# A change to a kernel

A Trainium2 kernel in raw Bass. Each change is traced through the code before it is run; then its result is given, and at the end why.

## The inputs

From the reference program:

~~~python
kernel_name = 'mk_hybrid_d1_jaxref_r8_4f3e2b'
~~~

The reference program's inputs, by name, type and shape:

~~~text
L0_attn_a_x: float32 [2, 1024, 128]
L0_attn_a_Wq1: float32 [128, 128]
L0_attn_a_Wq2: float32 [128, 128]
L0_attn_a_Wk1: float32 [128, 128]
L0_attn_a_Wk2: float32 [128, 128]
L0_attn_a_Wv: float32 [128, 256]
L0_attn_a_Wc: float32 [256, 128]
L0_attn_a_lq1: float32 [16, 8]
L0_attn_a_lk1: float32 [16, 8]
L0_attn_a_lq2: float32 [16, 8]
L0_attn_a_lk2: float32 [16, 8]
L0_attn_b_Wq: float32 [128, 1024]
L0_attn_b_Wk: float32 [128, 1024]
L0_attn_b_Wv: float32 [128, 1024]
L0_attn_b_Wo: float32 [1024, 128]
L0_attn_b_Wa: float32 [128, 16]
L0_attn_b_ba: float32 [16]
L0_ffn_router_w: float32 [8, 128]
L0_ffn_w_gate: float32 [8, 128, 512]
L0_ffn_w_up: float32 [8, 128, 512]
L0_ffn_w_down: float32 [8, 512, 128]
~~~

## The kernel

This version passes the check below. Parts that the changes do not touch are left out, as marked.

~~~python
import math
from contextlib import ExitStack
import concourse.bass as bass
from concourse import mybir
F32 = mybir.dt.float32
BF16 = mybir.dt.bfloat16
U32 = mybir.dt.uint32
ALU = mybir.AluOpType
ACT = mybir.ActivationFunctionType
AX = mybir.AxisListType
P = 128
LAMBDA_INIT = 0.8 - 0.6 * math.exp(-0.3 * (2 - 1))
# ... lines 13 to 47 left out
def diff_attention(nc, X, W3, ident, identb, io, router_w, scratch, norm, route, load_next):
    NB, NTOK, D, H, HS = 2, 1024, 128, 16, 8
    NT = NB * NTOK // P
    KB = NTOK // P
    G = NB * H // 2
# ... lines 53 to 61 left out
    with ExitStack() as ctx:
        def sb(name, shape, dt=F32):
            return ctx.enter_context(nc.sbuf_tensor(name, shape, dt))
# ... lines 65 to 87 left out
        lam, lsum, lexp = sb("lam", [P, H]), sb("a_ls", [P, 2, H]), sb("a_le", [P, 2, H])
# ... lines 89 to 105 left out
        with ExitStack() as c2:
            def sb2(name, shape, dt=F32):
                return c2.enter_context(nc.sbuf_tensor("a_" + name, shape, dt))
# ... lines 109 to 112 left out
            ve, rstd = (sb2(n, [P, NT]) for n in ("ve", "rstd"))
            RWL, centre, WCT = sb2("RWL", [P, E]), sb2("centre", [P, P]), sb2("WCT", [P, 2 * P])
            WV, wv_mean = sb2("WV", [P, 2 * P]), sb2("wv_mean", [P, H])
            LQ, lp = sb2("LQ", [P, 4, H, HS]), sb2("lp", [P, 2, H, HS])
# ... lines 117 to 125 left out
            wv_centred, v_done, v_taken = map(s2, ("wv_centred", "v_done", "v_taken"))
# ... lines 127 to 136 left out
            rows = [(qk, h, c) for c in range(2) for h in range(2) for qk in range(2)]
            with nc.Block() as block:
# ... lines 139 to 150 left out
                def _(pool):
# ... lines 152 to 154 left out
                    nc.gpsimd.tensor_scalar(centre[:], ident[:], -1.0 / D, None, ALU.add).then_inc(centre_set, 1)
# ... lines 156 to 168 left out
                    for n, (qk, h, c) in enumerate(rows):
# ... lines 170 to 174 left out
                def _(pe):
                    def turn_x(q):
                        if q >= 2:
                            pe.wait_ge(xt_copied, q - 1)
                        for t in range(4 * q, 4 * q + 4):
                            pe.wait_ge(xn_ready, t + 1)
                            last = nc.tensor.transpose(tp[:, q % 2, (t % 4) * P:(t % 4 + 1) * P], XN[:, t, :], ident[:])
# ... lines 182 to 186 left out
                    for k in range(2):
                        last = nc.tensor.transpose(pv[:, 1, k * P:(k + 1) * P], WCX[:, k, 0:P], ident[:])
# ... lines 189 to 198 left out
                    for n, (qk, h, c) in enumerate(rows):
# ... lines 200 to 210 left out
                        nc.tensor.matmul(pv[:, n % 2, 0:2 * P], XNT[:, n * P:(n + 1) * P], WVC, start=True, stop=True)\
                          .then_inc(v_done, 1)
# ... lines 213 to 216 left out
                    for n in range(len(rows), NT):
# ... lines 218 to 221 left out
                def _(act):
# ... lines 223 to 228 left out
                    def deviation(b):
                        act.wait_ge(ln_var, b + 1)
                        nc.scalar.activation(sdev[:, BT * b:BT * b + BT], ve[:, BT * b:BT * b + BT], ACT.Sqrt)\
# ... lines 232 to 247 left out
                    for n in range(len(rows) + 1):
                        if n < len(rows):
# ... lines 250 to 254 left out
                        if n:
# ... lines 256 to 258 left out
                            nc.scalar.activation(second[:, (n - 1) % 3], rest[:, (n - 1) % 3], ACT.Copy,
                                                 scale=factor[:, rows[n - 1][0], 1:2]).then_inc(second_ready, 1)
                        if n in (4, 6):
                            turned_copy(n // 2)
                        if n:
                            act.wait_ge(v_done, n)
# ... lines 265 to 267 left out
                def _(dve):
# ... lines 269 to 280 left out
                    def reciprocal(b):
                        dve.wait_ge(ln_sd, b + 1)
                        chain.link(nc.vector.reciprocal(rstd[:, BT * b:BT * b + BT], sdev[:, BT * b:BT * b + BT]))
                    def normalise(q):
                        for t in range(4 * q, 4 * q + 4):
                            nc.vector.tensor_scalar(XN[:, t, :], X[:, t, :], mv[:, t, 0:1], rstd[:, t:t + 1],
                                                    ALU.subtract, ALU.mult).then_inc(xn_ready, 1)
                    def row(n):
# ... lines 289 to 291 left out
                        nc.vector.scalar_tensor_tensor(out=rest[:, n % 3], in0=first[:, n % 3],
                                                       scalar=factor[:, rows[n][0], 0:1], in1=pp[:, n % 3, :],
# ... lines 294 to 312 left out
                    heads = WV[:].rearrange("p (h v) -> p h v", h=H)
                    chain.link(nc.vector.reduce_sum(wv_mean[:], heads, AX.X))
                    chain.link(nc.vector.tensor_scalar(wv_mean[:], wv_mean[:], 1.0 / 16, None, ALU.mult))
                    nc.vector.tensor_tensor(WVC.rearrange("p (h v) -> p h v", h=H), heads,
                                            wv_mean[:].unsqueeze(2).to_broadcast([P, H, 16]), ALU.subtract)\
# ... lines 318 to 338 left out
        with ExitStack() as c2:
# ... lines 340 to 349 left out
            def sb2(name, shape, dt=F32):
                return c2.enter_context(nc.sbuf_tensor(name, shape, dt))
# ... lines 352 to 360 left out
            TP = [S1[:, t].rearrange("p a f -> p (a f)") for t in range(2)]
# ... lines 362 to 430 left out
            with nc.Block() as block:
# ... lines 432 to 463 left out
                def _(pe):
                    def max_slot(n):
# ... lines 466 to 469 left out
                        if kind == "turn":
                            pe.wait_ge(m_part, g + 1)
                            nc.tensor.transpose(S1[0:U * KB, b, 0, 0:P], mxc[:], ident[:]).then_inc(s1_done, 1)
# ... lines 473 to 514 left out
                    def value_step(g, n, part):
# ... lines 516 to 522 left out
                        for i, kb, shift, col, end in spans:
                            mid = min(max(col + cut - done, col), end)
                            done += end - col
                            if mid > col:
                                parts[0].append((i, kb, shift, col, mid))
                            if end > mid:
                                parts[1].append((i, kb, shift, mid, end))
# ... lines 530 to 540 left out
                        for m, (i, kb, shift, col, end) in enumerate(parts[part]):
                            last = m == len(parts[part]) - 1 and (part == 1 or not parts[1])
                            for u in range(U):
                                slot = ((g * N2 + i) * U + u) % NPB
                                ins = nc.tensor.matmul(PV[32 * u:32 * u + 32, shift + col:shift + end],
# ... lines 546 to 549 left out
                    def turn(t):
# ... lines 551 to 557 left out
                        for hp in range(8):
                            last = nc.tensor.transpose(TP[t % 2][:, hp * P:(hp + 1) * P],
                                                       OT[:, b * 8 + hp, qb * P:(qb + 1) * P], ident[:])
                        last.then_inc(tp_done, 1)
                    def turn_back(p):
# ... lines 563 to 570 left out
                        rows = yn[:, p % 2].rearrange("p t h v -> p (t h v)")
                        for j in range(4):
                            last = nc.tensor.transpose(YT[p % 2][:, j * P:(j + 1) * P], rows[:, j * P:(j + 1) * P], ident[:])
# ... lines 574 to 647 left out
                def _(act):
# ... lines 649 to 654 left out
                    nc.scalar.activation(lexp[:], lsum[:], ACT.Exp).then_inc(lexp_ready, 1)
# ... lines 656 to 676 left out
                    for n in range(G * N2):
                        g, i = divmod(n, N2)
                        for u in range(U):
# ... lines 680 to 691 left out
                            nc.scalar.activation(PB[:, j % NPB, :], S2[:, j % 3, :], ACT.Exp, scale=SC).then_inc(exp_done, 1)
                    def deviation(lo, hi):
                        act.wait_ge(var_ready, hi)
                        nc.scalar.activation(sd[:, lo:hi], var[:, lo:hi], ACT.Sqrt, scale=1.0 / 16, bias=eps[:])\
# ... lines 696 to 770 left out
                def _(dve):
# ... lines 772 to 841 left out
                    def divide(t):
                        b = t % 2
                        sums = TP[b].rearrange("p (k h a v) -> p k h a v", k=8, h=2, a=2)
                        dve.wait_ge(tp_done, t + 1)
                        chain.link(nc.vector.reciprocal(rd[:, b], sums[:, :, :, :, 16]))
                        chain.link(nc.vector.tensor_tensor(rd[:, b, :, :, 1], rd[:, b, :, :, 1], lam_b, ALU.mult))
                        for a, out in ((1, y2[:, b]), (0, y[:, t])):
                            last = nc.vector.tensor_tensor(out, sums[:, :, :, a, 0:16],
# ... lines 850 to 918 left out
    NT = 16
# ... lines 920 to 928 left out
def moe(nc, tag, X, W3, ident, scratch, norm, route, statistics_done, deviations_done, experts_loaded, loads, store=None, follow=None):
    E, FF, NT, SLOTS = Router.E, Router.FF, Router.NT, Router.SLOTS
    FK = FF // P
    NTOK, ROWS = NT * P, 2 * NT * P
    NQ, TQ = 4, 4
    XD, YD = scratch["xn"], scratch["yd"]
# ... lines 935 to 938 left out
    with ExitStack() as ctx:
        def sb(name, shape, dt=F32):
            return ctx.enter_context(nc.sbuf_tensor(f"{tag}_{name}", shape, dt))
        def ps(name, shape):
            return ctx.enter_context(nc.psum_tensor(f"{tag}_{name}", shape, F32))
        def sems(names):
            return [nc.alloc_semaphore(f"{tag}_{name}") for name in names.split()]
        stats, mv, sd, rstd, shift = norm["stats"], norm["mv"], norm["sd"], sb("rstd", [P, NT]), sb("shift", [P, NT])
# ... lines 947 to 953 left out
        far, far_exp, far_sum = (sb(k, [P, NT]) for k in ("far", "far_exp", "far_sum"))
        unread = sb("unread", [P, 2])
# ... lines 956 to 985 left out
        def quarter(q):
            return slice(TQ * q, TQ * q + TQ)
        def results_in(eng, k):
            for b in range(YB):
                eng.wait_ge(ys_stored[b], 16 * len(range(b, SLOTS, YB)))
            rows = YD[k * NTOK:(k + 1) * NTOK, :].rearrange("(p t) d -> p t d", t=NT)
            for q in range(NQ):
                eng.dma_start(GB[:, q, k], rows[:, quarter(q), :]).then_inc(gathered[q][k], 16)
        with nc.Block() as block:
            @block.sync
            def _(sp):
                for q in range(NQ):
                    sp.wait_ge(xn_ready, TQ * q + TQ)
                    sp.dma_start(XD[q * TQ * P:(q + 1) * TQ * P, :].rearrange("(t p) d -> p t d", p=P), XN[:, quarter(q), :])\
# ... lines 1000 to 1044 left out
            def _(pe):
# ... lines 1046 to 1062 left out
                def x_turn(s):
# ... lines 1064 to 1066 left out
                    nc.tensor.transpose(XT[:, 0:P], xs[:, s % XB], ident[:]).then_inc(xt_done, 1)
                def up(s):
                    pe.wait_ge(w_copied, s + 1)
                    pe.wait_ge(xt_copied, s + 1)
                    for k, H, done in ((0, GP, g_done), (1, UP, u_done)):
                        for j in range(FK):
                            last = nc.tensor.matmul(H[:, s % 2, j * P:(j + 1) * P], wgu[:, s % 2, k, j * P:(j + 1) * P],
# ... lines 1074 to 1095 left out
                def output_weights():
                    WOX = follow["WOX"]
                    pe.wait_ge(follow["first_loaded"], 16 * 3)
                    for c in range(2):
                        for j in range(4):
                            last = nc.tensor.transpose(UP[:, c, j * P:(j + 1) * P], WOX[:, 4 * c + j, 0:P], ident[:])
# ... lines 1102 to 1108 left out
                def unread_products(count):
                    for _ in range(count):
                        nc.tensor.transpose(UP[:, 1, 0:P], ident[:], ident[:])
                if follow is not None:
                    output_weights()
                    unread_products(26)
            @block.scalar
            def _(act):
                if statistics_done < NT:
                    act.wait_ge(var_ready, 1)
                nc.scalar.activation(sd[:, deviations_done:], mv[:, deviations_done:, 1], ACT.Sqrt, bias=norm["eps"][:])\
                  .then_inc(sd_ready, 1)
                act.wait_ge(shift_ready, 1)
                for t in range(NT):
                    nc.scalar.activation(XN[:, t, :], X[:, t, :], ACT.Identity, scale=rstd[:, t:t + 1],
                                         bias=shift[:, t:t + 1]).then_inc(xn_ready, 1)
                act.wait_ge(far_ready, 1)
                nc.scalar.activation(far_exp[:], far[:], ACT.Exp).then_inc(far_exp_ready, 1)
                act.wait_ge(far_exp_ready, 1)
                nc.scalar.activation(unread[:, 0:1], far_exp[:, 0:1], ACT.Silu)
# ... lines 1129 to 1141 left out
                act.wait_ge(experts_loaded, loads)
                act.wait_ge(etab_ready, 1)
                w_copy(0)
                x_copy(0)
                w_copy(1)
                for s in range(SLOTS):
                    if s + 1 < SLOTS:
                        x_copy(s + 1)
                    silu(s)
                    if s + 2 < SLOTS:
                        w_copy(s + 2)
                def weigh(q):
                    act.wait_ge(gathered[q][1], 16)
                    for t in range(TQ):
                        nc.scalar.activation(GB[:, q, 1, t], GB[:, q, 1, t], ACT.Copy,
                                             scale=wts[:, 1, TQ * q + t:TQ * q + t + 1]).then_inc(weighted, 1)
                if follow is None:
                    results_in(act, 1)
# ... lines 1160 to 1170 stand in the diff
            def _(dve):
                chain = Chain(dve, step_done)
                if statistics_done < NT:
                    for t in range(statistics_done, NT):
                        last = nc.vector.bn_stats(stats[:, t], X[:, t])
                    chain.link(last)
                    for t in range(NT):
                        last = nc.vector.bn_aggr(mv[:, t], stats[:, t])
                    last.then_inc(var_ready, 1)
                def scale():
                    dve.wait_ge(sd_ready, 1)
                    chain.link(nc.vector.reciprocal(rstd[:], sd[:]))
                    nc.vector.scalar_tensor_tensor(out=shift[:], in0=mv[:, :, 0], scalar=-1.0, in1=rstd[:], op0=ALU.mult,
                                                   op1=ALU.mult).then_inc(shift_ready, 1)
                if statistics_done == NT:
                    scale()
                dve.wait_ge(rc_done, 1)
                dve.wait_ge(const_r, 2)
# ... lines 1189 to 1218 left out
                nc.vector.tensor_tensor(far[:], far[:], rstd[:], ALU.mult).then_inc(far_ready, 1)
# ... lines 1220 to 1237 left out
                chain.link(nc.vector.tensor_scalar_add(far_sum[:], far_exp[:], 1.0))
                chain.link(nc.vector.reciprocal(wts[:, 0], far_sum[:]))
                chain.link(nc.vector.tensor_tensor(wts[:, 1], far_exp[:], wts[:, 0], ALU.mult))
# ... lines 1241 to 1254 left out
                for q in range(NQ if follow is None else 0):
# ... lines 1256 to 1263 left out
                    nc.vector.tensor_tensor(X[:, quarter(q), :], X[:, quarter(q), :], GB[:, q, 1], ALU.add)\
                      .then_inc(summed, 1)
def decay_attention(nc, X, ident, weights, LR, norm, route, front):
    NQ, TQ = 4, 4
    XNT, GB, gathered, wts, WAX, ba, XN = (front[k] for k in ("XNT", "GB", "gathered", "wts", "WAX", "ba", "XN"))
    NT, CPS, D, H, DH = 16, 8, 128, 16, 64
    HP, HG = H // 2, 8
    VW = DH + 1
    EPS = 1e-6
    with ExitStack() as ctx:
        def sb(name, shape, dt=F32):
            return ctx.enter_context(nc.sbuf_tensor("d_" + name, shape, dt))
# ... lines 1276 to 1280 left out
        triu = sb("triu", [P, P])
        gate_d = sb("gate", [P, 4])
        LTS = sb("LTS", [P, 2, P])
        LQ = sb("LQ", [P, 2, H, P])
        ones = sb("ones", [P, P])
        la, L, nL, eL, wk = (sb(n, [P, NT, H]) for n in ("la", "L", "nL", "eL", "wk"))
        dec = sb("dec", [P, NT, HP])
        S = sb("S", [P, HP, 2, VW])
        V1 = sb("V1", [P, 2, H, VW])
        xc = sb("xc", [P, 2, P])
        etmp = sb("etmp", [P, 4, 512])
        enegs = sb("enegs", [P, 2, 512])
        Kn = sb("Kn", [P, 2, H * DH])
        QT = sb("QT", [P, 2, HP, P])
        KT = sb("KT", [P, 2, HP, P])
        KS = sb("KS", [P, 2, H * DH])
        SD = sb("SD", [P, HP, 2, VW])
        DM = sb("DM", [P, 4, 2, 2, P])
        WB = sb("WB", [P, 2, 2, 2, P])
# ... lines 1300 to 1306 stand in the diff
            return slice(TQ * q, TQ * q + TQ)
        rd = sb("rd", [P, H])
        YN = sb("YN", [P, H * DH])
        YTS = sb("YTS", [P, HP, P])
        def psum(name, shape):
            return ctx.enter_context(nc.psum_tensor("d_" + name, shape, F32))
        PA, AT = psum("PA", [P, 2, 512]), psum("AT", [P, 2, 512])
        OI, OX = psum("OI", [P, 512]), psum("OX", [P, 512])
        TR, SU = psum("TR", [P, 4, P]), psum("SU", [P, 512])
        names = ("xc_ready", "proj_done", "elu_done", "v_done", "exp_done", "yt_done", "yt_copied", "kt_done",
                 "kt_copied", "at_done", "expd_done", "neg_done", "w_done", "inter_done", "intra_done",
                 "ox_ready", "comb_done", "rd_step", "rd_ready", "yn_done", "wo_done", "x_added", "su_done", "ks_done",
                 "sd_done", "supd_done", "masked", "stats_done", "moments_done")
        (xc_ready, proj_done, elu_done, v_done, exp_done, yt_done, yt_copied, kt_done,
         kt_copied, at_done, expd_done, neg_done, w_done, inter_done, intra_done,
# ... lines 1322 to 1328 stand in the diff
        LR0 = (AT[:, 1], OI[:])
        laB = KS[:, 1].rearrange("p (h n) -> p h n", n=P)
        first_values = (SU[:], TR[:].rearrange("p j n -> p (j n)"))
        lq_loaded = [sem(f"lq_loaded{b}") for b in range(2)]
        lab_ready, rows_done, best_d = map(sem, ("lab_ready", "rows_done", "best"))
        (const_d, ez_ready, lz_ready, la_ready, l_done, rem_ready, l_ready, e_ready,
         lt_done, lt_copied, lt_stored, nl_ready, cut_ready) = map(
            sem, ("const", "ez_ready", "lz_ready", "la_ready", "l_done",
                  "rem_ready", "l_ready", "e_ready", "lt_done", "lt_copied", "lt_stored", "nl_ready", "cut_ready"))
        (weighted, first_added, summed, front_step, moments_ready, dev_ready, scale_ready, rows_ready, rows_turned,
         turned_copied, z_done, z_step, z_taken, mz_ready) = map(
            sem, ("weighted", "first_added", "summed", "front_step", "moments_ready", "dev_ready", "scale_ready", "rows_ready",
                  "rows_turned", "turned_copied", "z_done", "z_step", "z_taken", "mz_ready"))
        last_rows, last_turned_copied, second_added, shift_ready = map(
            sem, ("last_rows", "last_turned_copied", "second_added", "shift_ready"))
        def constants():
            nc.gpsimd.memset(ones[:], 1.0).then_inc(const_d, 1)
            nc.gpsimd.memset(triu[:], 1.0).then_inc(const_d, 1)
            nc.gpsimd.wait_ge(const_d, 2)
            nc.gpsimd.affine_select(out=triu[:], in_=triu[:], compare_op=ALU.is_ge, fill=0.0, base=0,
                                    pattern=[[1, P]], channel_multiplier=-1).then_inc(const_d, 1)
            nc.gpsimd.memset(V1[:, :, :, DH:VW], 1.0).then_inc(const_d, 1)
            nc.gpsimd.memset(S[:], 0.0).then_inc(const_d, 1)
        with nc.Block() as block:
# ... lines 1353 to 1366 left out
            def _(pe):
# ... lines 1368 to 1379 left out
                def queries(n, b, c):
                    pe.wait_ge(v_done, n * 2 + (c + 1))
# ... lines 1382 to 1386 left out
                def keys_turn(n, b, c):
                    if c:
                        pe.wait_ge(kt_copied, n * 2 + 1)
                    else:
# ... lines 1391 to 1393 left out
                        elif n == 1:
                            pe.wait_ge(v_done, 2)
                    for j in range(4):
                        hp = 4 * c + j
                        last = nc.tensor.transpose(TR[:, j], Kn[:, b, hp * P:(hp + 1) * P], ident[:])
                    last.then_inc(kt_done, 1)
                def rows_turn(q):
                    if q >= 2:
                        pe.wait_ge(turned_copied, q - 1)
                    for j in range(TQ):
                        if q < NQ - 1:
                            pe.wait_ge(rows_ready, TQ * q + j + 1)
                        else:
                            pe.wait_ge(last_rows, j + 1)
                        last = nc.tensor.transpose(ROWS_TURNED[q][:, j * P:(j + 1) * P], XN[:, TQ * q + j, :], ident[:])
                    last.then_inc(rows_turned, 1)
                def decay_logits(q):
                    if q < NQ - 1:
                        pe.wait_ge(turned_copied, q + 1)
                    else:
                        pe.wait_ge(last_turned_copied, 1)
                    for t in range(TQ * q, TQ * q + TQ):
                        last = nc.tensor.matmul(ZP[:, t * HE:(t + 1) * HE], XNT[:, t * P:(t + 1) * P], WAX[:],
                                                start=True, stop=True)
                    if q == NQ - 1:
                        last.then_inc(z_done, 1)
                def rows_of_first(g):
                    for h in range(4):
                        last = nc.tensor.matmul(LR0[g][:, h * P:(h + 1) * P], laB[:, 4 * g + h], triu[:], start=True, stop=True)
# ... lines 1423 to 1429 stand in the diff
                    for g in range(2):
                        last = nc.tensor.transpose(LTP[:, g * P:(g + 1) * P],
                                                   L[:, CPS * g:CPS * g + CPS].rearrange("p t h -> p (t h)"), ident[:])
                    last.then_inc(lt_done, 1)
                def outputs_turn(t, c):
                    if c:
                        pe.wait_ge(yt_copied, t * 2 + 1)
                    else:
                        pe.wait_ge(yn_done, t + 1)
                        pe.wait_ge(kt_copied, t * 2 + 4 if not isinstance(t, int) or t < NT - 1 else 2 * NT)
                    for j in range(4):
                        hp = 4 * c + j
                        last = nc.tensor.transpose(TR[:, j], YN[:, hp * P:(hp + 1) * P], ident[:])
                    last.then_inc(yt_done, 1)
                def last_turn(c):
                    pe.wait_ge(last_yn, c + 1)
                    if c == 0:
                        pe.wait_ge(yt_copied, 2 * NT - 2)
                    for j in range(4):
                        hp = 4 * c + j
                        last = nc.tensor.transpose(LAST_TURNED[c][:, j * P:(j + 1) * P], YN[:, hp * P:(hp + 1) * P], ident[:])
# ... lines 1451 to 1457 left out
                def project_out(t, half_updates):
                    pe.wait_ge(yt_copied, t * 2 + 2)
                    pe.wait_ge(supd_done, half_updates)
                    for hp in range(HP):
                        last = nc.tensor.matmul(SU[:, 0:D + E], YTS[:, hp], WOX[:, hp], start=(hp == 0), stop=(hp == HP - 1))
                    last.then_inc(wo_done, 1)
                def scores(t, b, c):
# ... lines 1465 to 1468 left out
                    for i in (2 * c, 2 * c + 1):
                        for r in range(2):
                            for a in range(2):
                                q = slice(64 * a, 64 * a + 64)
                                col = (2 * (i % 2) + r) * P
                                last = nc.tensor.matmul(AT[:, a, col:col + P], KT[q, b, 2 * i + r], QT[q, b, 2 * i + r],
                                                        start=True, stop=True)
                        last.then_inc(at_done, 1)
                def across_chunks(t, b, i):
# ... lines 1478 to 1481 left out
                    for j in range(2):
                        hp = 2 * i + j
                        last = nc.tensor.matmul(OX[:, 2 * j * VW:2 * (j + 1) * VW], QT[:, b, hp, :],
# ... lines 1485 to 1497 left out
                def state(t, b, c):
                    if c == 0:
# ... lines 1500 to 1502 left out
                        else:
                            pe.wait_ge(v_done, 1)
# ... lines 1505 to 1509 left out
                    for j in range(4):
                        for h in range(2):
                            hh = 2 * (4 * c + j) + h
                            last = nc.tensor.matmul(SU[64 * h:64 * h + 64, j * VW:(j + 1) * VW],
# ... lines 1514 to 1555 left out
                        last = nc.tensor.matmul(PA[:, c, j * P:(j + 1) * P], WQ[:, hp * P:(hp + 1) * P], xc[:, 0],
                                                start=True, stop=True)
                    last.then_inc(proj_done, 1)
                def unread_products(count):
                    for _ in range(count):
                        nc.tensor.transpose(OI[:, 0:P], ident[:], ident[:])
                def first_keys_turn(c):
                    pe.wait_ge(elu_done, c + 1)
                    if c:
                        pe.wait_ge(kt_copied, 1)
                    for j in range(4):
                        hp = 4 * c + j
                        last = nc.tensor.transpose(TR[:, j], Kn[:, 0, hp * P:(hp + 1) * P], ident[:])
                    last.then_inc(kt_done, 1)
                unread_products(12)
                pe.wait_ge(weighted, TQ)
                unread_products(18)
                rows_turn(0)
# ... lines 1574 to 1602 stand in the diff
                rows_of_decays()
                pe.wait_ge(lt_copied, 1)
                pe.wait_ge(expd_done, 1)
                scores(0, 0, 0)
                pe.wait_ge(z_taken, 1)
                pe.wait_ge(v_done, 2)
                step(0, 0)
                pe.wait_ge(supd_done, 1)
                for _ in range(10):
                    nc.tensor.transpose(SU[:, 0:P], ident[:], ident[:])
                step(1, 1)
                over_pairs(pe, 2, NT - 1, step)
                step(NT - 1, (NT - 1) % 2, last=True)
                last_turn(1)
                last_project(0)
                last_project(1)
            @block.scalar
            def _(act):
                def exp_(n, k, j, done=None):
# ... lines 1622 to 1628 left out
                    nc.scalar.activation(etmp[:, k], enegs[:, k % 2], ACT.Exp, scale=-1.0).then_inc(exp_done, 1)
                def v_copy(n, b, c):
# ... lines 1631 to 1634 left out
                    nc.scalar.activation(V1[:, b, 8 * c:8 * c + 8, 0:DH], PA[:, c].rearrange("p (h v) -> p h v", v=DH),
                                         ACT.Copy).then_inc(v_done, 1)
                def kt_copy(n, b, c):
# ... lines 1638 to 1640 left out
                    nc.scalar.activation(KT[:, b, 4 * c:4 * c + 4], TR[:], ACT.Copy).then_inc(kt_copied, 1)
                def yt_copy(t, c):
# ... lines 1643 to 1645 left out
                    nc.scalar.activation(YTS[:, 4 * c:4 * c + 4], TR[:], ACT.Copy).then_inc(yt_copied, 1)
                def exp_decay(t, b, i):
# ... lines 1648 to 1651 left out
                    for j in range(4):
                        h = 4 * i + j
                        last = nc.scalar.activation(DM[:, i, j % 2, j // 2], LQ[:, b, h], ACT.Exp, bias=nL[:, t, h:h + 1])
# ... lines 1655 to 1660 left out
                def deviations(n, ts, ready):
                    act.wait_ge(moments_ready, ready)
                    nc.scalar.activation(sd[:, ts], mv[:, ts, 1], ACT.Sqrt, bias=norm["eps"][:]).then_inc(dev_ready, 1)
                def rows(q):
                    act.wait_ge(shift_ready, q + 1)
                    for t in range(TQ * q, TQ * q + TQ):
                        nc.scalar.activation(XN[:, t], X[:, t], ACT.Identity, scale=rstd[:, t:t + 1],
                                             bias=shift[:, t:t + 1]).then_inc(rows_ready, 1)
# ... lines 1669 to 1672 left out
                def first_exp(k):
                    act.wait_ge(neg_done, k + 1)
                    nc.scalar.activation(etmp[:, k], enegs[:, k % 2], ACT.Exp).then_inc(exp_done, 1)
                def first_kt_copy(c):
                    act.wait_ge(kt_done, c + 1)
                    nc.scalar.activation(KT[:, 0, 4 * c:4 * c + 4], TR[:], ACT.Copy).then_inc(kt_copied, 1)
                def decays():
                    act.wait_ge(mz_ready, 1)
                    act.wait_ge(const_d, 1)
                    nc.scalar.activation(ez[:], mz[:], ACT.Exp).then_inc(ez_ready, 1)
                    act.wait_ge(ez_ready, 1)
                    nc.scalar.activation(lz[:], ez[:], ACT.Ln, bias=ones[:, 0:1]).then_inc(lz_ready, 1)
                def first_exp_decay(g):
                    act.wait_ge(rows_done, g + 1)
                    act.wait_ge(nl_ready, 1)
                    for j in range(4):
                        h = 4 * g + j
                        last = nc.scalar.activation(DM[:, g, j % 2, j // 2], LR0[g][:, j * P:(j + 1) * P], ACT.Exp,
                                                    bias=nL[:, 0, h:h + 1])
                    last.then_inc(expd_done, 1)
                def factors():
                    act.wait_ge(rem_ready, 1)
                    nc.scalar.activation(eL[:], L[:], ACT.Exp).then_inc(e_ready, 1)
                    tp = LTOT.rearrange("p (t k h) -> p t k h", t=NT, h=2)
                    for r in range(2):
                        q = slice(64 * r, 64 * r + 64)
                        nc.scalar.activation(dec[q], tp[q, :, :, r], ACT.Exp).then_inc(e_ready, 1)
                    nc.scalar.activation(wk[:], rem[:], ACT.Exp).then_inc(e_ready, 1)
# ... lines 1701 to 1705 left out
                    if not last:
                        exp_(n, 0, 0)
                        exp_(n, 1, 1)
                    exp_decay(t, b, 2)
                    for c in range(2):
                        if not last:
                            v_copy(n, nb, c)
                        if not first:
                            yt_copy(t - 1, c)
                    exp_decay(t, b, 3)
                    if not last:
                        for c in range(2):
                            kt_copy(n, nb, c)
                            exp_(n, 2 + c, 4 + c)
                        exp_decay(n, nb, 0)
                weigh_results(0)
                weigh_results(1)
                weigh_results(2)
# ... lines 1724 to 1738 stand in the diff
                first_kt_copy(1)
# ... lines 1740 to 1745 stand in the diff
                step(0, 0)
                step(1, 1)
                over_pairs(act, 2, NT - 1, step)
                step(NT - 1, (NT - 1) % 2, last=True)
                for c in range(2):
                    act.wait_ge(last_turned, c + 1)
                    nc.scalar.activation(LAST_YTS[:, 4 * c:4 * c + 4].rearrange("p k n -> p (k n)"), LAST_TURNED[c], ACT.Copy)\
                      .then_inc(last_copied, 1)
                act.wait_ge(moments_done, NT - 2)
                nc.scalar.activation(norm["sd"][:, 0:NT - 2], norm["mv"][:, 0:NT - 2, 1], ACT.Sqrt, bias=norm["eps"][:])
            @block.gpsimd
            def _(pool):
                def x_copy(n, b):
                    if from_(n, 2):
                        pool.wait_ge(proj_done, (n - 1) * 6)
                    if n // TQ < NQ - 1:
                        pool.wait_ge(turned_copied, n // TQ + 1)
                    else:
                        pool.wait_ge(last_turned_copied, 1)
                    nc.gpsimd.tensor_copy(xc[:, b], XNT[:, bass.ds(n * P, P)]).then_inc(xc_ready, 1)
                def add_second(q):
                    pool.wait_ge(weighted, TQ * q + TQ)
                    nc.gpsimd.tensor_tensor(X[:, quarter(q), :], X[:, quarter(q), :], GB[:, q, 1], ALU.add)\
                      .then_inc(second_added, 1)
                def last_quarter():
                    pool.wait_ge(scale_ready, NQ)
                    for t in range(NT - TQ, NT):
                        nc.gpsimd.tensor_scalar(XN[:, t], X[:, t], mv[:, t, 0:1], rstd[:, t:t + 1], ALU.subtract, ALU.mult)\
                          .then_inc(last_rows, 1)
                def mask(t, i):
                    pool.wait_ge(expd_done, t * 4 + (i + 1))
                    nc.gpsimd.tensor_tensor(gate_d[:, i:i + 1], ident[:, 0:1], ident[:, 0:1], ALU.add)
# ... lines 1778 to 1781 left out
                def keys_decayed(t, b):
# ... lines 1783 to 1785 left out
                    nc.gpsimd.tensor_tensor(KS[:, b].rearrange("p (h v) -> p h v", v=DH),
                                            Kn[:, b].rearrange("p (h v) -> p h v", v=DH),
                                            wk[:, bass.ds(t, 1), :].rearrange("p o h -> p (o h)").unsqueeze(2)
                                            .to_broadcast([P, H, DH]), ALU.mult).then_inc(ks_done, 1)
# ... lines 1790 to 1797 left out
                def divide(t, b):
# ... lines 1799 to 1801 left out
                    nc.gpsimd.tensor_tensor(YN[:].rearrange("p (h v) -> p h v", v=DH), O[:, b, :, 0:DH],
                                            rd[:].unsqueeze(2).to_broadcast([P, H, DH]), ALU.mult).then_inc(yn_done, 1)
# ... lines 1804 to 1837 left out
            def _(dve):
# ... lines 1839 to 1853 left out
                def weigh(t, i):
# ... lines 1855 to 1858 left out
                    nc.vector.tensor_tensor(WB[:, i % 2].rearrange("p a r n -> p a (r n)"),
                                            AT[:, :, (i % 2) * 2 * P:(i % 2 + 1) * 2 * P],
                                            DM[:, i].rearrange("p a r n -> p a (r n)"), ALU.mult).then_inc(w_done, 1)
                def combine(t, b, i):
# ... lines 1863 to 1865 left out
                    nc.vector.tensor_tensor(ox[:], OX[:, 0:4 * VW].rearrange("p (h v) -> p h v", v=VW),
# ... lines 1867 to 1890 left out
                def update(t, c):
# ... lines 1892 to 1894 left out
                    for h in range(2):
                        q = slice(64 * h, 64 * h + 64)
                        last = nc.vector.tensor_tensor(S[q, 4 * c:4 * c + 4, h, :],
                                                       SU[q, 0:4 * VW].rearrange("p (k v) -> p k v", v=VW),
                                                       SD[q, 4 * c:4 * c + 4, h, :], ALU.add)
                    last.then_inc(supd_done, 1)
                def add_out(t):
# ... lines 1902 to 1905 left out
                    out = SU if t < NT - 1 else LAST_OUT
# ... lines 1907 to 1914 left out
                def add_results(q):
# ... lines 1916 to 1924 left out
                    else:
# ... lines 1926 to 1928 left out
                        nc.vector.tensor_tensor(X[:, quarter(q), :], X[:, quarter(q), :], GB[:, q, 1], ALU.add)\
# ... lines 1930 to 1938 left out
                def row_scales(q):
                    dve.wait_ge(dev_ready, q + 1)
                    nc.vector.reciprocal(rstd[:, quarter(q)], sd[:, quarter(q)]).then_inc(scale_ready, 1)
                    if q < NQ - 1:
                        dve.wait_ge(scale_ready, q + 1)
                        dve.wait_ge(moments_ready, q + 1)
                        nc.vector.scalar_tensor_tensor(out=shift[:, quarter(q)], in0=mv[:, quarter(q), 0], scalar=-1.0,
                                                       in1=rstd[:, quarter(q)], op0=ALU.mult, op1=ALU.mult).then_inc(shift_ready, 1)
# ... lines 1947 to 1951 left out
                def last_turned_copy():
                    dve.wait_ge(rows_turned, NQ)
                    nc.vector.tensor_copy(XNT[:, (NQ - 1) * TQ * P:], ROWS_TURNED[NQ - 1]).then_inc(last_turned_copied, 1)
                def decay_terms():
                    zr = ZP[:, 0:NT * HE].rearrange("p (t h) -> p t h", h=HE)
                    dve.wait_ge(z_done, 1)
                    nc.vector.tensor_tensor(zz[:], zr[:, :, 0:H], ba[:].unsqueeze(1).to_broadcast([P, NT, H]), ALU.add)\
                      .then_inc(z_step, 1)
                    dve.wait_ge(z_step, 1)
                    nc.vector.scalar_tensor_tensor(out=mz[:], in0=zz[:], scalar=-1.0, in1=zz[:], op0=ALU.mult, op1=ALU.min)\
                      .then_inc(mz_ready, 1)
                    nc.vector.tensor_tensor(LX[:], zr[:, :, H:], sd[:].unsqueeze(2).to_broadcast([P, NT, E]), ALU.mult)\
                      .then_inc(z_taken, 1)
                def decays():
                    dve.wait_ge(lz_ready, 1)
                    nc.vector.scalar_tensor_tensor(out=la[:], in0=zz[:], scalar=0.0, in1=lz[:], op0=ALU.min,
                                                   op1=ALU.subtract).then_inc(la_ready, 1)
                def first_logs(g):
                    nc.vector.tensor_copy(laB[:, 4 * g:4 * g + 4], la[:, 0, 4 * g:4 * g + 4].unsqueeze(2).to_broadcast([P, 4, P]))\
                      .then_inc(lab_ready, 1)
# ... lines 1972 to 1980 stand in the diff
                    dve.wait_ge(lt_done, 1)
                    nc.vector.tensor_copy(LTS[:].rearrange("p g n -> p (g n)"), LTP[:, 0:2 * P]).then_inc(lt_copied, 1)
                def cut():
                    dve.wait_ge(e_ready, 3)
                    for h in range(2):
                        nc.vector.memset(eL[:, CPS * h, :], 0.0).then_inc(cut_ready, 1)
                        nc.vector.memset(dec[:, CPS * h, :], 0.0).then_inc(cut_ready, 1)
                    dve.wait_ge(cut_ready, 4)
                def choose(t):
                    dve.wait_ge(x_added, t + 1)
                    best_experts(nc, choices, route, (t,))
                def moments(t):
                    dve.wait_ge(stats_done, t + 1)
                    nc.vector.bn_aggr(norm["mv"][:, t], norm["stats"][:, t]).then_inc(moments_done, 1)
                def step(t, b, last=False):
                    first = isinstance(t, int) and t == 0
                    n, nb = t + 1, 1 - b
                    combine(t, b, 0)
# ... lines 1999 to 2022 left out
                        last_outputs(t, b, 1)
                    else:
                        reciprocals(t, b)
                        weigh(n, 0)
                    if not first:
                        add_out(t - 1)
                def first_values_copy(c):
                    dve.wait_ge(proj_done, 3 if c == 0 else 6)
                    nc.vector.tensor_copy(V1[:, 0, 8 * c:8 * c + 8, 0:DH],
                                          first_values[c].rearrange("p (h v) -> p h v", v=DH)).then_inc(v_done, 1)
                dve.wait_ge(front["first_loaded"], 16 * 3)
                fronts.link(nc.vector.tensor_scalar_add(ba[:], ba[:], front["shift"]))
                add_results(0)
                row_moments(0)
                for q in range(1, NQ):
                    add_results(q)
                    row_scales(q - 1)
                    row_moments(q)
# ... lines 2041 to 2052 stand in the diff
                elu(0, 3, 5, QT[:, 0, 4:8].rearrange("p k q -> p (k q)"))
                first_values_copy(1)
                decays()
                dve.wait_ge(la_ready, 1)
                first_logs(0)
                first_logs(1)
                sums_of_decays()
                rows_copy()
                cut()
                weigh(0, 0)
                step(0, 0)
                step(1, 1)
                over_pairs(dve, 2, NT - 1, step)
                step(NT - 1, (NT - 1) % 2, last=True)
                statistics(NT - 2)
                moments(NT - 2)
                choose(NT - 2)
                add_out(NT - 1)
# ... lines 2071 to 2074 left out
def program(nc, io, out, upto="all"):
    NT = 16
    with ExitStack() as ctx:
# ... lines 2078 to 2080 left out
        ident = ctx.enter_context(nc.sbuf_tensor("ident", [P, P], F32))
# ... lines 2082 to 2084 left out
        norm = {n: ctx.enter_context(nc.sbuf_tensor("norm_" + n, shape, F32)) for n, shape in
# ... lines 2086 to 2091 left out
        scratch = {"lr": nc.dram_tensor("l_rows", [NT, 16, P], F32, kind="Internal"),
                   "qk": nc.dram_tensor("qk_parts", [2, 3, 8, 16, 2, 2, 1024], BF16, kind="Internal"),
                   "xn": nc.dram_tensor("xn_rows", [NT * P, P], F32, kind="Internal"),
                   "yd": nc.dram_tensor("yd_rows", [2 * NT * P + Router.SLOTS * P, P], F32, kind="Internal")}
        with nc.Block() as block:
            @block.gpsimd
            def _(pool):
                nc.gpsimd.memset(ident[:], 0.0).then_inc(ident_zero, 1)
# ... lines 2100 to 2104 left out
                for m in (ident, identb):
# ... lines 2106 to 2109 left out
        with nc.cleanup_on_exit():
            diff_attention(nc, X, W3, ident, identb, a, f["router_w"], scratch, norm, route,
# ... lines 2112 to 2136 left out
        decay_front = {"XNT": XNT, "WAX": WAX, "WOX": WOX, "ba": ba, "shift": 2.0, "wts": wts, "GB": GB, "XN": XN,
                       "gathered": gathered, "load_first": load_first_weights, "first_loaded": first_loaded,
                       "load_again": load_again}
        if upto != "attn_a":
            with nc.cleanup_on_exit():
                moe(nc, "m1", X, W3, ident, scratch, norm, route, NT // 2, 0, experts_loaded, 48,
                    follow=decay_front)
        if upto not in ("attn_a", "ffn1"):
            with nc.cleanup_on_exit():
                decay_attention(nc, X, ident, (WQ, WK, WV, WOX, d_loaded), scratch["lr"], norm, route, decay_front)
# ... lines 2147 to 2150 left out
        if upto == "all":
            with nc.cleanup_on_exit():
                moe(nc, "m2", X, W3, ident, scratch, norm, route, NT, NT - 2, experts_loaded, 48 + 64, store_out)
# ... lines 2154 to 2175 left out
~~~

## The check

Each version is built for the chip and then run in the instruction-level simulator with its race detector on. The run must end, and the outputs must be finite and agree with the reference within bounds. A version can fail by a data race, a semaphore race, a deadlock, NaN or inf, wrong values, a read of memory that it has not written, or a refusal by the build. The simulator fills memory that was never written with NaN and refuses most reads of bytes that still belong to an earlier tile.

## Change 1, to the kernel above

~~~diff
--- before.py
+++ after.py
@@ -1160,11 +1160,11 @@
                     for q in range(NQ):
                         weigh(q)
                 else:
+                    nc.scalar.activation(unread[:, 1:2], far_exp[:, 0:1], ACT.Sqrt)
                     for c in range(2):
                         act.wait_ge(wo_turned, c + 1)
                         nc.scalar.activation(YTS[:, c * TQ * P:(c + 1) * TQ * P], UP[:, c], ACT.Copy).then_inc(wo_copied, 1)
                     results_in(act, 1)
-                    nc.scalar.activation(unread[:, 1:2], far_exp[:, 0:1], ACT.Sqrt)
                     act.wait_ge(wor_done, 1)
                     nc.scalar.activation(follow["WOX"][:, :, P:], UP[:, 0, 0:8 * E].rearrange("p (k e) -> p k e", e=E), ACT.Copy)
             @block.vector
@@ -1300,7 +1300,7 @@
         ox = sb("ox", [P, 4, VW])
         O = sb("O", [P, 2, H, VW])
         zz, mz, ez, lz, rem = (sb(n, [P, NT, H]) for n in ("zz", "mz", "ez", "lz", "rem"))
-        rstd, shift, gone = sb("rstd", [P, NT]), sb("shift", [P, NT]), sb("gone", [P, 1])
+        rstd, shift, gone = sb("rstd", [P, NT]), sb("shift", [P, NT]), sb("gone", [P, 2])
         sd, mv, stats = norm["sd"], norm["mv"], norm["stats"]
         HE = H + E
         def quarter(q):
@@ -1322,7 +1322,7 @@
          ox_ready, comb_done, rd_step, rd_ready, yn_done, wo_done, x_added, su_done, ks_done,
          sd_done, supd_done, masked, stats_done, moments_done) = map(sem, names)
         ROWS_TURNED = (AT[:, 0], AT[:, 1], AT[:, 0], AT[:, 1])
-        ZP, LP, LTOT, LTP = OX, SU[:, 0:NT * H], SU[:, NT * H:2 * NT * H], AT[:, 0]
+        ZP, LP, LTOT, LTP = OX, SU[:, 0:NT * H], TR[:].rearrange("p j n -> p (j n)")[:, 0:NT * H], AT[:, 0]
         LAST_TURNED = (TR[:].rearrange("p j n -> p (j n)"), PA[:, 1])
         LAST_OUT, LAST_YTS = PA[:, 0], KT[:, NT % 2]
         last_yn, last_turned, last_copied, last_out = map(sem, ("last_yn", "last_turned", "last_copied", "last_out"))
@@ -1423,7 +1423,8 @@
                     last.then_inc(rows_done, 1)
                 def decays_summed():
                     laf = la[:].rearrange("p t h -> p (t h)")
-                    nc.tensor.matmul(LP, triu[:], laf, start=True, stop=True)
+                    nc.tensor.matmul(LP, triu[:], laf, start=True, stop=True).then_inc(l_done, 1)
+                    rows_of_first(0)
                     nc.tensor.matmul(LTOT, ones[:], laf, start=True, stop=True).then_inc(l_done, 1)
                 def rows_of_decays():
                     pe.wait_ge(l_ready, 1)
@@ -1574,29 +1575,28 @@
                 unread_products(4)
                 pe.wait_ge(w_loaded, 16 * 3)
                 keys(0, 0)
+                rows_turn(1)
                 first_values_of(0)
-                rows_turn(1)
+                rows_turn(2)
                 decay_logits(0)
                 decay_logits(1)
                 unread_products(4)
-                rows_turn(2)
                 decay_logits(2)
                 unread_products(6)
+                rows_turn(3)
                 first_keys_turn(0)
                 first_queries(0)
                 first_keys_turn(1)
-                rows_turn(3)
                 pe.wait_ge(elu_done, 2)
                 first_queries(1)
                 decay_logits(3)
                 pe.wait_ge(kt_copied, 2)
                 first_values_of(1)
-                unread_products(6)
+                unread_products(18)
                 pe.wait_ge(const_d, 5)
                 pe.wait_ge(lab_ready, 1)
                 pe.wait_ge(last_turned_copied, 1)
-                rows_of_first(0)
-                pe.wait_ge(v_done, 1)
+                pe.wait_ge(v_done, 2)
                 decays_summed()
                 pe.wait_ge(lab_ready, 2)
                 rows_of_first(1)
@@ -1724,15 +1724,15 @@
                 deviations(0, quarter(0), 1)
                 weigh_results(3)
                 rows(0)
+                deviations(1, quarter(1), 2)
                 turned_copy(0)
-                deviations(1, quarter(1), 2)
                 rows(1)
                 deviations(2, quarter(2), 3)
+                rows(2)
+                deviations(3, quarter(3), 4)
+                nc.scalar.activation(gone[:, 0:1], ident[:, 0:1], ACT.Exp)
                 turned_copy(1)
-                rows(2)
                 turned_copy(2)
-                deviations(3, quarter(3), 4)
-                nc.scalar.activation(gone[:], ident[:, 0:1], ACT.Exp)
                 first_exp(0)
                 first_exp(1)
                 first_kt_copy(0)
@@ -1740,6 +1740,7 @@
                 first_exp(2)
                 first_exp(3)
                 decays()
+                nc.scalar.activation(gone[:, 1:2], ident[:, 0:1], ACT.Exp)
                 first_exp_decay(0)
                 factors()
                 first_exp_decay(1)
@@ -1972,9 +1973,11 @@
                 def sums_of_decays():
                     dve.wait_ge(l_done, 1)
                     sums = LP.rearrange("p (t h) -> p t h", h=H)
-                    nc.vector.tensor_scalar_mul(nL[:], sums, -1.0).then_inc(nl_ready, 1)
+                    nc.vector.tensor_scalar_mul(nL[:, 0], sums[:, 0], -1.0).then_inc(nl_ready, 1)
                     nc.vector.tensor_copy(L[:], sums).then_inc(l_ready, 1)
+                    nc.vector.tensor_scalar_mul(nL[:, 1:], sums[:, 1:], -1.0).then_inc(nl_ready, 1)
                     dve.wait_ge(l_ready, 1)
+                    dve.wait_ge(l_done, 2)
                     nc.vector.tensor_tensor(rem[:], LTOT.rearrange("p (t h) -> p t h", h=H), L[:], ALU.subtract)\
                       .then_inc(rem_ready, 1)
                 def rows_copy():
@@ -2041,12 +2044,12 @@
                 first_neg(0)
                 row_scales(NQ - 1)
                 first_neg(1)
+                dve.wait_ge(const_d, 4)
+                first_values_copy(0)
                 elu(0, 0, 0, Kn[:, 0, 0:512])
                 elu(0, 1, 1, Kn[:, 0, 512:1024])
-                dve.wait_ge(const_d, 4)
-                first_values_copy(0)
+                last_turned_copy()
                 first_neg(2)
-                last_turned_copy()
                 first_neg(3)
                 decay_terms()
                 elu(0, 2, 4, QT[:, 0, 0:4].rearrange("p k q -> p (k q)"))
~~~

### Trace

1. Hunks in order.
- `moe` scalar: the unread `Sqrt` into `unread[:, 1:2]` moves ahead of the `wo_copied` copies.
- `gone` grows from `[P, 1]` to `[P, 2]`.
- `LTOT` leaves `SU` columns 256..511 for `TR` columns 0..255.
- `decays_summed`: the LP product now increments `l_done`; `rows_of_first(0)` runs between the two products.
- PE: `rows_turn(1)`, `(2)` and `(3)` move earlier; `unread_products(18)`; the wait becomes `v_done` 2.
- ACT: `deviations` and `rows` move ahead of `turned_copy`; a second `gone` activation is added.
- DVE `sums_of_decays`: `nL` is split, `nl_ready` reaches 2, and a wait `l_done` 2 is added.
- DVE: `first_values_copy(0)` goes before the two `elu`; `last_turned_copy` goes before `first_neg(2)`.

2. `Sqrt` in `moe`. It reads `far_exp[:, 0:1]`, which ACT waited for at `act.wait_ge(far_exp_ready, 1)`. It writes column 1 of `unread`; the Silu writes column 0. No printed line reads `unread`. An early table switch costs time only. Closed.

3. `gone`. `gone[:, 0:1]` and `gone[:, 1:2]` both fit `[P, 2]`, both read `ident`, and nothing printed reads them. The growth is 4 bytes per partition. Closed.

4. Is TR free when `LTOT` is written? Its earlier users are `first_keys_turn(0)` and `(1)` (read by `first_kt_copy`) and `first_values[1]`, which is TR. PE waits `kt_copied` 2 before `first_values_of(1)`. The DVE read of TR is `first_values_copy(1)`, whose increment takes `v_done` from 1 to 2; `first_values_copy(0)` gives the first, on the same queue. The new `pe.wait_ge(v_done, 2)` stands before `decays_summed()`, so TR has been read. SU, read by `first_values_copy(0)`, is covered by the same wait. The shape also holds: TR is 512 fp32, one bank, and 256 columns are taken; `start=True` clears that bank's bits while nothing else accumulates there.

5. Who overwrites TR afterwards, and are the `LTOT` readers finished? The readers are `rem` on DVE and the two `dec` activations in `factors()` on ACT. PE waits `lt_copied` 1, posted by `rows_copy`, which follows `rem` on the DVE queue. On ACT, however, `expd_done` 1 comes from `first_exp_decay(0)`, before `factors()`, so that wait does not cover `dec`.
The next TR writer in `step(0, 0)` is `keys_turn(1, 1, c)`, with the printed wait `v_done` 2. It transposes `Kn[:, 1]`, which the elu of n = 1 must fill. That elu needs `etmp` from `exp_(1, 0, 0)`, which ACT issues in its `step(0, 0)`, after `factors()` and `first_exp_decay(1)`. ScalarE is strict FIFO according to the Trainium skill's TensorE page, so both `dec` reads come first. The exact wait of `keys_turn` on the elu is in left-out lines, but the kernel passing before needs it for `Kn` itself. `outputs_turn(0, 0)` waits `yn_done`, later still. The reads of TR hold.

6. Could ACT and DVE collide in the TR bank? `factors()` begins with `act.wait_ge(rem_ready, 1)`, posted by the DVE instruction that reads `LTOT`; afterwards DVE reads AT and OX. While `rem` reads TR, ACT is in `first_exp_decay(0)` on `AT[:, 1]`. No overlap, and the Trainium skill's PSUM page asks for separation by bank and quadrant.

7. `l_done`. PE posts 1 after LP, then 2 after LTOT. DVE waits 1, reads LP in SU, and meanwhile PE writes `AT[:, 1]` and TR: other banks. `rem` is preceded by `dve.wait_ge(l_done, 2)`. Both increments come from one engine in order, as MATMULs complete in program order, so each threshold has one meaning.

8. `rows_of_first(0)` in its new place writes `AT[:, 1]`. The earlier occupant, `ROWS_TURNED[3]`, is released by `pe.wait_ge(last_turned_copied, 1)`. `laB` groups 0..3 come with `lab_ready` 1. Since `laB` is copied from `la` after `la_ready`, `la` is complete too. `const_d` 5 covers `triu` and `ones`. `rows_done` still goes 1, then 2. Closed.

9. `nL` split. `nL[:, 0]` posts `nl_ready` 1; `first_exp_decay(g)` reads only `nL[:, 0, h]`. Is row 1 written before `exp_decay(1, 1, 0)` at the end of ACT's first step? The write of `nL[:, 1:]` precedes `rem` on DVE; ACT waits `rem_ready` in `factors()` before that step. VectorE is a FIFO, and the code relies on one trailing increment likewise in `update`. `[P, 15, 16]` matches on both sides. Step 0's `exp_decay(0, b, 2)` uses row 0. Ordered.

10. PE rows against ACT copies. `rows_turn(1)` needs `rows_ready` 8, from `rows(1)`, after `turned_copy(0)`, which needs only `rows_turned` 1. `rows_turn(2)` needs `turned_copied` 1 and `rows_ready` 12; `rows(2)` is ahead of `turned_copy(1)`. It writes `AT[:, 0]` while `turned_copy(1)` reads `AT[:, 1]`. `rows_turn(3)` needs `turned_copied` 2, then writes `AT[:, 1]` while `turned_copy(2)` may read `AT[:, 0]`. Separate banks throughout. `decay_logits(1)` waits 2 and `decay_logits(2)` waits 3, both delivered.

11. Cycle through `deviations`? ACT's `deviations(1)` waits `moments_ready` 2; DVE reaches `row_moments(1)` after `row_scales(0)`, which needs `dev_ready` 1 only. `deviations(2)` needs 3, after `row_scales(1)` with `dev_ready` 2, already posted. `deviations(3)` needs 4, after `row_scales(2)` with `dev_ready` 3. No loop.

12. Cycle through the last quarter? `rows_turn(3)` now precedes `first_keys_turn(0)` and needs `last_rows`, which needs `scale_ready` 4: DVE `row_scales(NQ - 1)` after `first_neg(0)`, fed by `keys(0, 0)` earlier on PE. `keys(0, 0)` needs `xc` from `turned_copied` 1. The Pool main sequence is left out; `last_quarter` itself waits only on `scale_ready`. DVE's `last_turned_copy` needs `rows_turned` 4, which PE posts without needing `first_neg(2)`. `first_values_copy(0)` needs `proj_done` 3 from `first_values_of(0)`, ahead of any PE wait on `elu_done`. `const_d` 4 rests on `constants()`: memsets and an `affine_select` that waits only for the first two. No cycle is visible.

13. `enegs` and PA reuse. `first_neg(2)` still follows `elu(0, 0, 0)`, which consumes `first_exp(0)`'s result, so `enegs[:, 0]` has been read. `first_queries(0)` still follows `first_keys_turn(0)` with `elu_done` 1. Both orders are intact.

14. Weighing: the riskiest access is `LTOT` in TR. Its write is closed by `pe.wait_ge(v_done, 2)`, and its overwrite by the chain from `factors()` through `exp_` and elu to `Kn[:, 1]`. The residual doubt is the left-out `keys_turn` waits and Pool order. No fault was found, so a pass is to be expected.

Verdict before the run: it passes the check (chance of passing: 86 in 100).

### Result

The version passed the check. It also gave the right result on a Trainium2 chip.

## Why change 1 passed

A near version failed with a data race:

~~~text
PsumBankConflict: PSUM bank conflict (core 0): DVE READ(d_SU) and the earlier PE WRITE(d_SU) both use PSUM bank 7, partitions 0-31, and nothing orders them: the earlier instruction is PE instruction #4410 and engine DVE is only synchronized with PE instructions through #4405.
Prior Instruction I-12784 :  PE Matmult out=[dt.float32@d_SU_set+256:[[512, 128], [1, 256]]] in=[dt.float32@d_la_set:[[256, 128], [1, 256]], dt.float32@d_ones_set:[[128, 128], [1, 128]]] start_tensor_calc=True stop_tensor_calc=True tile_size=(128, 128) tile_position=(0, 0)  update:S[d_l_done]++1
[cut]
~~~

From that version to this one:

~~~diff
--- before.py
+++ after.py
@@ -1323,5 +1323,5 @@
          sd_done, supd_done, masked, stats_done, moments_done) = map(sem, names)
         ROWS_TURNED = (AT[:, 0], AT[:, 1], AT[:, 0], AT[:, 1])
-        ZP, LP, LTOT, LTP = OX, SU[:, 0:NT * H], SU[:, NT * H:2 * NT * H], AT[:, 0]
+        ZP, LP, LTOT, LTP = OX, SU[:, 0:NT * H], TR[:].rearrange("p j n -> p (j n)")[:, 0:NT * H], AT[:, 0]
         LAST_TURNED = (TR[:].rearrange("p j n -> p (j n)"), PA[:, 1])
         LAST_OUT, LAST_YTS = PA[:, 0], KT[:, NT % 2]
@@ -1597,5 +1597,5 @@
                 pe.wait_ge(lab_ready, 1)
                 pe.wait_ge(last_turned_copied, 1)
-                pe.wait_ge(v_done, 1)
+                pe.wait_ge(v_done, 2)
                 decays_summed()
                 pe.wait_ge(lab_ready, 2)
@@ -1975,8 +1975,8 @@
                     sums = LP.rearrange("p (t h) -> p t h", h=H)
                     nc.vector.tensor_scalar_mul(nL[:, 0], sums[:, 0], -1.0).then_inc(nl_ready, 1)
-                    dve.wait_ge(l_done, 2)
                     nc.vector.tensor_copy(L[:], sums).then_inc(l_ready, 1)
                     nc.vector.tensor_scalar_mul(nL[:, 1:], sums[:, 1:], -1.0).then_inc(nl_ready, 1)
                     dve.wait_ge(l_ready, 1)
+                    dve.wait_ge(l_done, 2)
                     nc.vector.tensor_tensor(rem[:], LTOT.rearrange("p (t h) -> p t h", h=H), L[:], ALU.subtract)\
                       .then_inc(rem_ready, 1)
~~~

The place most likely to break is the split of `l_done`. The LP product now posts 1 and the LTOT product posts 2, so DVE reads LP after `dve.wait_ge(l_done, 1)` while PE may still be writing LTOT. This is safe only if the two lie in different PSUM banks.

Here LP is `SU[:, 0:NT * H]` and LTOT is columns 0 to 255 of TR. DVE reads LTOT only after `dve.wait_ge(l_done, 2)`, and TR's earlier DVE reader, `first_values_copy(1)`, is awaited by `pe.wait_ge(v_done, 2)`.

The near version kept LTOT in `SU[:, NT * H:2 * NT * H]`. Its message names the PE write at `d_SU_set+256` from `d_ones_set`, the LTOT product, against a DVE read of `d_SU` in bank 7. DVE was synchronized with PE only through #4405, the write being #4410. There `nL[:, 0]` was computed from `sums[:, 0]` before `l_done` 2, so that read is likely the one; the message does not print the second instruction.

The deciding rule is that engines must be ordered per PSUM bank and quadrant, disjoint columns included. It comes from the Trainium skill's PSUM page, and the message agrees. In the kernel before the change, `l_done` was posted only after both products.

The trace in hindsight. Step 7 decided it: LP in SU and LTOT in TR are "other banks", with `l_done` 2 before `rem`; step 4 closes TR's earlier use. Step 5 rested on the left-out waits of `keys_turn` and the elu, step 12 on the left-out Pool order, and step 13 partly on the unprinted body of `elu`. The result settles these doubts for the simulator; the chip run gave the right result as well. The trace did not say that LTOT left in SU would collide, which the near version shows.

To carry over. When one completion count over two matmuls is split so that a reader may start after the first, check that the second writes another PSUM bank than the one being read, and that the new bank's last reader is awaited.
